# A change to a kernel

A Trainium2 kernel in raw Bass. Each change is traced through the code before it is run; then its result is given, and at the end why.

## The inputs

The reference program's inputs, by name, type and shape:

~~~text
x: float32 [32, 128, 2048]
itok_B_1_7: int32 [32]
itok_B_1_14: int32 [32]
L0_cond_weight: float32 [2048, 2048]
L0_cond_bias: float32 [2048]
L0_cond_lora_a_weights: float32 [8, 16, 2048]
L0_cond_lora_b_weights: float32 [8, 2048, 16]
L0_cond_scaling_factors: float32 [8]
L1_cond_weight: float32 [16, 2048, 2048]
~~~

## The kernel

This version passes the check below.

~~~python
from contextlib import ExitStack
import concourse.bass as bass
from concourse import mybir
F32 = mybir.dt.float32
F32R = mybir.dt.float32r
I32 = mybir.dt.int32
ALU = mybir.AluOpType
P = 128
NB = 32
T = 16
HT = 8
G = 4
NG = 4
NQ = 8
NA = 8
RANK = 16
NW = 16
C1 = 4
PART = (1, 0, 3, 2)
NU = 8
K = 7
LORA_K = (2, 3, 5, 6)
LATE_K = (2, 5, 6)
NRAW = 8
NWS = 4
NS = 6
NOST = 4
LA_AT = 6
KEEP = 4
SAVED = 8.0
IDS = 5 * NB + 3
STEP = 2048.0
WARM = 12
CONST_AT = 14
MM = 0.2267
LEAD = {"W": 8.0, "S": 13.0}
def plan_blocks():
    blocks = []
    held = []
    for g in range(NG):
        for k in range(K):
            if k == 2:
                blocks.append(("LA", g, 1))
            if k == (2 if g else 3):
                blocks.append(("LA", g, 3))
            late = []
            for o in range(HT):
                blocks.append(("W", g, k, o))
                if (k, o) == (0, LA_AT if g else HT - 1):
                    blocks += [("LA", g, 0), ("LA", g, 2)]
                if held:
                    blocks += held
                    held = []
                if k in LATE_K:
                    late.append(("LB", g, k, o))
                    if o:
                        blocks.append(late.pop(0))
            held += late
        for h in range(2):
            for kc in range(C1):
                for u in range(NU):
                    for j in range(3):
                        blocks.append(("S", g, h, kc, u, j))
                        if held:
                            blocks += held
                            held = []
    return blocks
COST = {"W": 24 * MM, "LA": 2.1, "LB": 0.24}
LORA_COST = 0.24
def raws_of(kind, index):
    if kind == "W":
        g, k, o = index
        if g and k in (1, 4, 5, 6):
            return [("scratch", k, o)]
        if not g and o < KEEP and k < 2:
            return [("w0", o + HT, 0), ("w0", o + HT, 1)] if k else [("keep", o)]
        return [[("w0", o, 0)],
                [("w0", o, 0), ("w0", o + HT, 0), ("w0", o + HT, 1)],
                [("w0", o, 1)],
                [("w0", o + HT, 1)],
                [("w0", o + HT, 0), ("w0", o, 0)],
                [("scratch", 1, o), ("w0", o, 1)],
                [("w0", o + HT, 0), ("w0", o + HT, 1)]][k]
    if kind == "X":
        g, k, b = index
        b11, _, b12, b22 = (("x", g, h, b, i) for h in range(2) for i in range(2))
        return [[],
                [b22],
                [],
                [("t2", g, b)],
                [b12, b22],
                [b22],
                [b11, b12]][k]
    if kind == "BS":
        return [("bt",) + index]
    if kind == "S":
        return [("w1",) + index]
    return []
def saved(kind, index):
    return (kind == "W" and index[0] == 0 and index[1] in (1, 4, 5, 6)) or (kind == "X" and index[1] == 1)
def pool_steps(kind, index):
    if kind == "W":
        g, k, o = index
        steps = []
        if g == 0:
            steps = {1: ["omit", "eye"] if o < KEEP else ["sub"], 4: ["sub"], 5: ["sub"], 6: ["add"]}.get(k, [])
        if k in (0, 3) or (g == 0 and k in (4, 6)):
            steps = steps + ["eye"]
        return steps
    if kind == "X":
        return {1: ["minus", "plus"], 3: ["less"], 4: ["sub"], 6: ["sub"]}.get(index[1], [])
    if kind == "S":
        g, h, kc, u, j = index
        return ["eye2"] if u // 2 == PART[kc] else []
    return []
def program(nc, xt, a0, w0, w1, bt, bias, ids, scal, eye, out):
    blocks = plan_blocks()
    at = {b: n for n, b in enumerate(blocks)}
    ts, te, now = [], [], 0.0
    for b in blocks:
        ts.append(now)
        now += COST[b[0]] if b[0] != "S" else (12 if b[5] == 0 else 6) * MM
        now += LORA_COST if b[0] == "W" and b[2] == 3 else 0.0
        te.append(now)
    slots = [b for b in blocks if b[0] in ("W", "S")]
    bs_done = ["LB", "LB"]
    slot_of, prior_of, last, count = {}, {}, [None] * NS, 0
    for n, b in enumerate(slots):
        if b[0] == "S" and slots[n - 1][0] != "S":
            last[NWS:] = [at[bs_done[i], b[1], LORA_K[2 + i], HT - 1] for i in range(2)]
        count = 0 if n and (b[0] == "S") != (slots[n - 1][0] == "S") else count
        slot_of[b] = count % (NS if b[0] == "S" else NWS)
        prior_of[b] = last[slot_of[b]]
        last[slot_of[b]] = at[b[:5] + (2,)] if b[0] == "S" and b[5] == 1 else at[b]
        count += 1
    def half_of(g, k):
        return (g + k) % 2
    def unit_of(g, s):
        return (HT * ((g + 1) % 2) if s < HT else HT * (g % 2)) + s % HT
    def half_done(g, k):
        if k >= 2:
            return at["W", g, k - 2, HT - 1]
        if g == 0:
            return None
        return at["S", g - 1, 1, C1 - 1, 3 if k == 0 else NU - 1, 2]
    def y_done(g, h, u):
        if h == 1:
            return at["S", g, 0, C1 - 1, u, 2]
        return at["W", g, 6 if u >= 4 else 5, HT - 1]
    splits = []
    for n, b in enumerate(slots):
        free = te[prior_of[b]] if prior_of[b] is not None else -100.0
        key = max(free + 0.2, ts[at[b]] - LEAD[b[0]])
        splits.append(((-100.0, -38.5)[n] if n < 2 else key, ts[at[b]], b[0], b[1:]))
    for g in range(NG):
        for k in range(K):
            n = half_done(g, k)
            need = ts[at["LA", g, 1] if k == 2 else at["W", g, k, 0]]
            free = te[n] if n is not None else -42.0 + 45.0 * k
            for b in range(G):
                if g == k == 0:
                    splits += [(-42.0 + b, need, "XH", (0, b)), (-38.0 + b, need, "XH", (1, b))]
                    continue
                key = free + 0.3 + (need - free) * (b + 0.2) / 4.6
                if k == 1:
                    key = ts[at["W", g, 0, 1]] + 4.0 + 9.0 * b
                splits.append((key, need, "X", (g, k, b)))
        for h in range(2):
            for u in range(NU):
                free, need = te[y_done(g, h, u)], ts[at["S", g, h, 0, u, 0]]
                if h == 1:
                    key = free + 3.0
                elif u < 4:
                    key = free + 4.0 + 9.0 * u
                else:
                    key = free + 1.5 + 3.0 * (u - 4)
                splits.append((key, need, "Y", (g, h, u)))
        for i, k in enumerate(LORA_K):
            for q in range(2):
                need = ts[at["W", g, k, 0]]
                splits.append((need - 16.0 + q, need, "BS", (g, i, q)))
    splits.sort()
    splits_key = {(kind, *index): key for key, _, kind, index in splits}
    number = {(kind, *index): n for n, (_, _, kind, index) in enumerate(splits)}
    def x_split(g, k, part=1):
        if g == k == 0:
            return max(number["XH", part, b] for b in range(G))
        return max(number["X", g, k, b] for b in range(G))
    place, prior, landed, raws = [], [], [], {}
    free_at = [-100.0 + i for i in range(NRAW)]
    owner = [None] * (NRAW + KEEP)
    fills = [0] * (NRAW + KEEP)
    saves, save_count = {}, [0] * NRAW
    pool_no, pool_total = {}, 0
    extra = [(-41.0, ("first",))]
    for g in range(NG):
        la_key = 30.2
        if g:
            la_key = te[at["S", g - 1, 1, C1 - 1, NU - 1, 2]] + 8.0
            begin = ts[at["S", g - 1, 1, 0, 0, 0]]
            extra += [(begin + 20.0 + 8.0 * b + 32.0 * n, ("x", g, i, b, 0)) for n, i in enumerate((1, 3, 2))
                      for b in range(G)]
        else:
            extra += [((8.4, 13.0, 18.5, 19.0)[b], ("x", 0, 2, b, 0)) for b in range(G)]
            extra += [(splits_key["W", 0, 1, b] + 1.0, ("x", 0, 3, b, 0)) for b in range(G)]
        extra.append((la_key, ("la", g, 0, (0, 1))))
        if g:
            extra.append((te[at["LA", g, 2]] + 0.6, ("la", g, 1, (0, 1))))
        else:
            extra += [(te[at["LA", g, 2]] + 0.6, ("la", g, 1, (0,))), (te[at["W", g, 2, 0]], ("la", g, 1, (1,)))]
        extra += [(te[at["W", g, 1 if g else 2, 2]] + 4.0 * b, ("x", g, 1, b, 1)) for b in range(G)]
    extra.sort()
    split_of = {}
    for n, (key_, _, kind, index) in enumerate(splits):
        raws[n] = []
        loads = raws_of(kind, index)
        for what in loads:
            if what[0] == "keep":
                k, begin = NRAW + what[1], key_
            else:
                k = min((i for i in range(NRAW) if owner[i] is None or split_of[owner[i]][0] != n),
                        key=lambda i: free_at[i])
                begin = free_at[k] if owner[k] is not None else key_
                final = len(raws[n]) + 1 == len(loads)
                free_at[k] = key_ + (SAVED if final and saved(kind, index) else 1.5 if final else -1.0)
            while extra and extra[0][0] <= begin:
                split_of[len(place)] = (-1, 0, extra.pop(0)[1])
                place.append(None)
                prior.append(None)
                landed.append(0)
            r = len(place)
            split_of[r] = (n, len(raws[n]), what)
            place.append(k)
            prior.append(owner[k] if k < NRAW else None)
            fills[k] += 16 * (2 if what[0] == "bt" else 1)
            landed.append(fills[k])
            raws[n].append((r, what))
            owner[k] = r
        if saved(kind, index):
            k = place[raws[n][-1][0]]
            save_count[k] += 16
            saves[n] = (raws[n][-1][0], save_count[k])
        for step, what in enumerate(pool_steps(kind, index)):
            pool_total += 1
            pool_no[n, step] = pool_total
    dadd_no = {number["W", 0, 1, o]: o + 1 for o in range(HT)}
    def tile_done(g, k, o, part=0):
        return at["LB" if k in (2, 5) or (k == 6 and part) else "W", g, k, o]
    evictions = sorted((te[tile_done(g, k, o, part)], part, (g, k, o, part)) for g in range(NG) for k in range(1, K)
                       for o in range(HT) for part in range(2 if k in (4, 6) else 1))
    ev_no = {what: i + 1 for i, (_, _, what) in enumerate(evictions)}
    def out_no(g, h, kc, b):
        return ((g * 2 + h) * C1 + kc) * G + b
    with ExitStack() as ctx:
        def sb(name, shape, dt=F32):
            return ctx.enter_context(nc.sbuf_tensor(name, shape, dt))
        def sem(name):
            return ctx.enter_context(nc.semaphore(name))
        ops = sb("ops", [P, 2 * HT, 2, 512], F32R)
        cb = sb("cb", [P, 4, HT, 512])
        ws = sb("ws", [P, NS, 2, 1024], F32R)
        raw = sb("raw", [P, NRAW, 1024])
        lows = sb("lows", [P, G * P], F32R)
        ost = sb("ost", [P, NOST, 512])
        eye_s = sb("eye_s", [P, P])
        bias_s = sb("bias_s", [P, T])
        sorted_f = sb("sorted_f", [P, NB])
        order_i = sb("order_i", [1, 4, NB], I32)
        mask = sb("mask", [P, NB])
        tiny = sb("tiny", [NB, 2])
        scal_s = sb("scal_s", [P, 2 * NA])
        first = cb[:, 0].rearrange("p o n -> p (o n)")
        wide = first[0:NB, 0:P]
        ids_i = first[0:NB, 128:128 + IDS].bitcast(I32)
        ids_f = first[0:NB, 384:384 + IDS]
        row_f, index_row = ids_f[:, 0:NB + 1], ids_f[:, NB + 1:2 * NB + 2]
        index_col, id14_col = ids_f[:, 2 * NB + 1:2 * NB + 2], ids_f[:, NB:NB + 1]
        id7_col = ids_f[:, 2 * NB + 2:2 * NB + 3]
        sides = ids_f[:, 2 * NB + 3:4 * NB + 3].rearrange("p (s n) -> p s n", s=2)
        places = ids_f[:, 4 * NB + 3:5 * NB + 3]
        near = first[0:NB, 640:704].rearrange("p (s n) -> p s n", s=2)
        base, pair, key = (first[0:NB, c:c + NB + 1] for c in (704, 740, 776))
        below, put, ones = (first[0:NB, c:c + NB] for c in (812, 844, 876))
        rank, odd_i = first[0:NB, 908:909], first[0:NB, 912:912 + NB + 1].bitcast(I32)
        bank = [ctx.enter_context(nc.psum_tensor(f"acc{i}", [P, 512], F32)) for i in range(8)]
        acca = bank[7]
        s_const = sem("s_const")
        s_eye = sem("s_eye")
        s_ids = sem("s_ids")
        s_ones = sem("s_ones")
        s_key = sem("s_key")
        s_count = sem("s_count")
        s_put = sem("s_put")
        s_order = sem("s_order")
        s_mask = sem("s_mask")
        s_first = [sem(f"s_first{b}") for b in range(G)]
        s_raw = [sem(f"s_raw{i}") for i in range(NRAW + KEEP)]
        s_x = [[sem(f"s_x{i}_{b}") for b in range(G)] for i in range(1, 4)]
        s_la = [sem(f"s_la{j}") for j in range(2)]
        s_save = [sem(f"s_save{i}") for i in range(NRAW)]
        s_pool = sem("s_pool")
        s_dadd = sem("s_dadd")
        s_hi = sem("s_hi")
        s_lo = sem("s_lo")
        s_mm = sem("s_mm")
        s_ev0 = sem("s_ev0")
        s_v = sem("s_v")
        s_low = sem("s_low")
        s_ev1 = sem("s_ev1")
        s_out = [sem(f"s_out{i}") for i in range(NOST)]
        w0_sums = nc.dram_tensor("w0_sums", (4, HT, P, 1024), F32).ap()
        x_sums = nc.dram_tensor("x_sums", (NG, G, P, 1024), F32).ap()
        sum_of = {1: 0, 4: 1, 5: 2, 6: 3}
        def la(j, b, t):
            c = 256 * (b % 2) + 32 * t
            return ost[:, 2 * j + b // 2, c:c + 32]
        def xt_tile(i, b):
            return cb[:, i, 2 * b:2 * b + 2, :].rearrange("p t n -> p (t n)")
        def x_ready(eng, i, b, fill):
            eng.wait_ge(s_x[i - 1][b], 16 * fill)
        def raw_tile(n, i):
            kind, index = splits[n][2:4]
            if raws[n][i][1][0] == "keep":
                return xt_tile(3, index[2])
            t = raw[:, place[raws[n][i][0]], :]
            if kind == "BS":
                return t[0:2 * RANK]
            return t
        def cube(g, h, u):
            return cb[:, 2 * h + u // 4, 2 * u % HT:2 * u % HT + 2, :]
        def bank_of(b):
            if b[0] in ("W", "LB"):
                _, g, k, o = b
                return bank[o % 4] if k == 6 else bank[4 + (HT * k + o) % 3]
            return None
        def acca_of(h, b):
            return (bank[3] if h else acca)[32 * b:32 * b + 32, P * b:P * b + P]
        def l1_bank(h, kc, b):
            return bank[(0 if (h * C1 + kc) % 2 else 4) + b]
        scalar_tasks, vector_tasks, stores = [], [], []
        for n, (key_, _, kind, index) in enumerate(splits):
            scalar_tasks.append((key_, n, "hi", index))
            vector_tasks.append((key_ + 1.2, n, "lo", index))
            if n in dadd_no:
                vector_tasks.append((key_ - 0.5, n, "dadd", index))
        vector_tasks.append((26.0, 0, "mask", None))
        for g in range(NG):
            vector_tasks.append((te[at["LA", g, 1]] + 0.2, 2 * g, "low", None))
            vector_tasks.append((te[at["W", g, 3, HT - 1]] + 0.2, 2 * g + 1, "low", None))
            for o in range(HT):
                scalar_tasks.append((te[at["W", g, 0, o]] + 0.5, g * HT + o, "ev0", (g, 0, o, 0)))
                for k in range(1, K):
                    for part in range(2 if k in (4, 6) else 1):
                        vector_tasks.append((te[tile_done(g, k, o, part)] + 0.5, part, "ev0", (g, k, o, part)))
            for h in range(2):
                for kc in range(C1):
                    for b in range(G):
                        end = te[at["S", g, h, kc, NU - 1, max(0, b - 1)]]
                        i = out_no(g, h, kc, b)
                        scalar_tasks.append((end + 0.6, i, "ev1", (g, h, kc, b)))
                        stores.append((end + 3.0, i, (g, h, kc, b)))
        scalar_tasks.sort(key=lambda t: t[:2])
        vector_tasks.sort(key=lambda t: t[:2])
        stores.sort()
        def load_order(eng, what, q, first=0, last=G):
            top = (NB, NW, NA, 2)[what]
            lo, hi = (G * q + first, G * q + last) if what < 3 else (q, q + 1)
            _, values = nc.values_load_multi_w_load_instructions(
                order_i[0:1, what, lo:hi], engines=[eng.engine], min_val=0, max_val=top - 1)
            return values
        def load_flags(eng, what, top):
            _, values = nc.values_load_multi_w_load_instructions(
                order_i[0:1, what, 0:NQ], engines=[eng.engine], min_val=0, max_val=top)
            return values
        def load_first(eng, part, b, batch):
            src = xt[bass.ds(batch, 1), 0].rearrange("a p n -> (a p) n")
            cols = slice(512 * part, 512 * part + 512)
            eng.dma_start(xt_tile(1, b)[:, cols], src[:, cols]).then_inc(s_first[b] if part else s_x[0][b], 16)
        block = ctx.enter_context(nc.Block())
        @block.sync
        def _(eng):
            registers = {}
            def order(q, what):
                if (what, q) not in registers:
                    registers.pop((what, q - 4 if what == 0 else q - 2), None)
                    registers[what, q] = load_order(eng, what, q)
                return registers[what, q]
            eng.dma_start(ids_i, ids).then_inc(s_ids, 16)
            eng.dma_start(eye_s[:], eye).then_inc(s_eye, 16)
            def store(i, where):
                g, h, kc, b = where
                batch = order(2 * g + h, 0)[b]
                eng.wait_ge(s_ev1, i + 1)
                eng.dma_start(out[bass.ds(batch, 1), :, PART[kc] * 512:PART[kc] * 512 + 512].rearrange("a p n -> (a p) n"),
                              ost[:, i % NOST, :]).then_inc(s_out[i % NOST], 16)
            stored, ordered, batches = 0, False, []
            for r in range(len(place)):
                n, i, what = split_of[r]
                if prior[r] is not None:
                    m, j, _ = split_of[prior[r]]
                    while stored < len(stores) and stores[stored][0] <= splits[m][0]:
                        store(*stores[stored][1:])
                        stored += 1
                    kind, index = splits[m][2:4]
                    if j + 1 < len(raws[m]):
                        if m in dadd_no and j == len(raws[m]) - 2:
                            eng.wait_ge(s_dadd, dadd_no[m])
                        else:
                            eng.wait_ge(s_pool, pool_no[m, j])
                    else:
                        eng.wait_ge(s_lo, m + 1)
                        if m in saves:
                            eng.wait_ge(s_save[place[r]], saves[m][1])
                if what[0] not in ("w0", "keep", "scratch", "t2") and not ordered:
                    ordered = True
                    eng.wait_ge(s_order, 1)
                if what[0] == "first":
                    for b in range(2):
                        batches.append(load_order(eng, 0, 0, b, b + 1)[0])
                        load_first(eng, 0, b, batches[b])
                    registers[0, 0] = batches + list(load_order(eng, 0, 0, 2, 4))
                    eng.wait_ge(s_x[0][0], 16)
                    for b in range(G):
                        load_first(eng, 1, b, registers[0, 0][b])
                    continue
                if what[0] == "la":
                    _, g, j, sets = what
                    if j:
                        eng.wait_ge(s_mm, at["LA", g, 2] + 1)
                    elif g:
                        while stored < g * len(stores) // NG:
                            store(*stores[stored][1:])
                            stored += 1
                        for i in range(NOST):
                            eng.wait_ge(s_out[i], 16 * (g * NB * C1 // NOST // NG))
                    else:
                        eng.wait_ge(s_order, 4)
                    for h in sets:
                        for b in range(G):
                            src = a0[bass.ds(order(2 * g + h, 2)[b], 1), b % 2, j].rearrange("a p n -> (a p) n")
                            cols = slice(256 * (b % 2), 256 * (b % 2) + 256)
                            eng.dma_start(ost[:, 2 * h + b // 2, cols], src).then_inc(s_la[h], 16)
                    continue
                if n < 0:
                    _, g, i, b, again = what
                    if again:
                        eng.wait_ge(s_pool, pool_no[number["X", g, 1, b], 1])
                        eng.wait_ge(s_mm, at["LA", g, 0] + 1)
                    elif g:
                        eng.wait_ge(s_lo, number["Y", g - 1, i // 2, 4 * (i % 2) + b] + 1)
                    elif i == 3:
                        eng.wait_ge(s_pool, pool_no[number["W", 0, 1, b], 0])
                    h, ih = (1, 1) if again else {1: (0, 0), 2: (1, 0), 3: (0, 1)}[i]
                    src = xt[bass.ds(order(2 * g + h, 0)[b], 1), ih].rearrange("a p n -> (a p) n")
                    eng.dma_start(xt_tile(i, b), src).then_inc(s_x[i - 1][b], 16)
                    continue
                if what[0] == "keep":
                    if what[1] != 1:
                        for o in (0, 1) if what[1] == 0 else (what[1],):
                            eng.dma_start(xt_tile(3, o), w0[o, 0]).then_inc(s_raw[NRAW + o], 16)
                    continue
                dst, done = raw[:, place[r], :], s_raw[place[r]]
                if what[0] == "w0":
                    eng.dma_start(dst, w0[what[1], what[2]]).then_inc(done, 16)
                elif what[0] == "scratch":
                    eng.dma_start(dst, w0_sums[sum_of[what[1]], what[2]]).then_inc(done, 16)
                elif what[0] == "t2":
                    eng.dma_start(dst, x_sums[what[1], what[2]]).then_inc(done, 16)
                elif what[0] == "x":
                    _, g, h, b, ih = what
                    src = xt[bass.ds(order(2 * g + h, 0)[b], 1), ih].rearrange("a p n -> (a p) n")
                    eng.dma_start(dst, src).then_inc(done, 16)
                elif what[0] == "bt":
                    _, g, k, q = what
                    h, oh = k // 2, k % 2
                    for b in range(2):
                        src = bt[bass.ds(order(2 * g + h, 2)[2 * q + b], 1), :, oh * 1024:(oh + 1) * 1024]
                        eng.dma_start(dst[RANK * b:RANK * (b + 1)], src.rearrange("a r n -> (a r) n"))\
                            .then_inc(done, 16)
                else:
                    _, g, h, kc, u, j = what
                    q = 2 * g + h
                    src = w1[bass.ds(order(q, 1)[j + (j > 0)], 1), PART[kc], u].rearrange("a p n -> (a p) n")
                    cond = {"cond": order(q, 3)[0], "cond_hint": False} if j == 2 else {}
                    eng.dma_start(dst, src, **cond).then_inc(done, 16)
                if r == CONST_AT:
                    eng.dma_start(scal_s[:], scal).then_inc(s_const, 16)
                    eng.dma_start(bias_s[:], bias).then_inc(s_const, 16)
            for i in range(stored, len(stores)):
                store(*stores[i][1:])
            for k in range(NOST):
                eng.wait_ge(s_out[k], 16 * (NB * C1 // NOST))
        @block.gpsimd
        def _(eng):
            eng.memset(tiny[:, 0:1], 0.0).then_inc(s_ones, 1)
            eng.memset(ones, 1.0).then_inc(s_ones, 1)
            eng.wait_ge(s_eye, 16)
            for n, (_, _, kind, index) in enumerate(splits):
                steps = pool_steps(kind, index)
                if kind == "X" and index == (0, 1, 0):
                    eng.wait_ge(s_lo, x_split(0, 0) + 1)
                elif kind == "X" and index[1] == 1 and index[2] == 0:
                    eng.wait_ge(s_mm, at["W", index[0], 0, 0] + 1)
                for i, step in enumerate(steps):
                    if step in ("minus", "plus", "less"):
                        g, _, b = index
                        t, c = raw_tile(n, 0), {"plus": 1, "minus": 2, "less": 3}[step]
                        if i:
                            eng.wait_ge(s_pool, pool_no[n, i - 1])
                        else:
                            r = raws[n][0][0]
                            eng.wait_ge(s_raw[place[r]], landed[r])
                        if step == "plus" and not g:
                            eng.wait_ge(s_first[b], 16)
                        x_ready(eng, c, b, 2 * g + 1 if c == 1 else g + 1)
                        x = xt_tile(c, b)
                        if step == "less":
                            eng.tensor_tensor(t, x, t, ALU.subtract).then_inc(s_pool, 1)
                        else:
                            eng.tensor_tensor(t, t, x, ALU.add if c == 1 else ALU.subtract).then_inc(s_pool, 1)
                        continue
                    if step == "omit":
                        r = raws[n][0][0]
                        eng.wait_ge(s_raw[place[r]], landed[r])
                        eng.wait_ge(s_lo, number["W", 0, 0, index[2]] + 1)
                        t = raw_tile(n, 0)
                        eng.tensor_tensor(t, t, xt_tile(3, index[2]), ALU.subtract).then_inc(s_pool, 1)
                        continue
                    if step in ("sub", "add"):
                        for j in range(2):
                            if not (i and j == 0):
                                r = raws[n][i + j][0]
                                eng.wait_ge(s_raw[place[r]], landed[r])
                        if i:
                            eng.wait_ge(s_pool, pool_no[n, i - 1])
                        a, b = raw_tile(n, i), raw_tile(n, i + 1)
                        eng.tensor_tensor(b, b, a, ALU.subtract if step == "sub" else ALU.add).then_inc(s_pool, 1)
                        continue
                    r = raws[n][-1][0]
                    t = raw_tile(n, len(raws[n]) - 1)
                    if i:
                        eng.wait_ge(s_pool, pool_no[n, i - 1])
                    if not i or n in dadd_no:
                        eng.wait_ge(s_raw[place[r]], landed[r])
                    if step == "eye":
                        v = t[:, P * index[2]:P * index[2] + P]
                        eng.tensor_tensor(v, v, eye_s[:], ALU.add).then_inc(s_pool, 1)
                    else:
                        c = 2 * index[3] % 4
                        for s2 in range(2):
                            v = t[:, 512 * s2 + P * (c + s2):512 * s2 + P * (c + s2) + P]
                            ins = eng.tensor_tensor(v, v, eye_s[:], ALU.add)
                        ins.then_inc(s_pool, 1)
        bs = ws[:, NWS:NS]
        def split_views(n):
            kind, index = splits[n][2:4]
            if kind == "BS":
                g, i, q = index
                src, dst = raw_tile(n, 0), bs[:, i % 2, q, :]
                return [(src, dst[r:r + 32]) for r in (32, 0)], [(src, dst[0:32], dst[64:96])]
            if kind == "Y":
                g, h, u = index
                k = unit_of(g, 2 * u)
                v, hi, lo = cube(g, h, u), ops[:, k:k + 2, 0, :], ops[:, k:k + 2, 1, :]
                return [(v, hi)], [(v, hi, lo)]
            if kind == "XH":
                part, b = index
                t = xt_tile(1, b)[:, 512 * part:512 * part + 512]
                i = 4 * part
                v = t.rearrange("p (t n) -> p t n", t=4)
                hi, lo = (ops[:, i:i + 4, w, P * b:P * b + P] for w in range(2))
                return [(v, hi)], [(v, hi, lo)]
            t = raw_tile(n, len(raws[n]) - 1) if raws[n] else xt_tile(index[1] + 1, index[2])
            if kind == "X":
                g, k, b = index
                i = HT * half_of(g, k)
                v = t.rearrange("p (t n) -> p t n", t=HT)
                hi, lo = (ops[:, i:i + HT, w, P * b:P * b + P] for w in range(2))
            else:
                k = slot_of[(kind,) + index]
                v, hi, lo = t, ws[:, k, 0, :], ws[:, k, 1, :]
            return [(v, hi)], [(v, hi, lo)]
        @block.scalar
        def _(eng):
            eng.wait_ge(s_ones, 1)
            eng.copy(tiny[:, 1:2], tiny[:, 0:1])
            eng.wait_ge(s_order, 1)
            batches = load_order(eng, 0, 0, 2, 4)
            for b in range(2):
                load_first(eng, 0, 2 + b, batches[b])
            for _, n, what, index in scalar_tasks:
                if what == "ev1":
                    g, h, kc, b = index
                    if n >= NOST:
                        eng.wait_ge(s_out[n % NOST], 16 * (n // NOST))
                    eng.wait_ge(s_mm, at["S", g, h, kc, NU - 1, max(0, b - 1)] + 1)
                    eng.copy(ost[:, n % NOST, :], l1_bank(h, kc, b)[:]).then_inc(s_ev1, 1)
                    continue
                if what == "ev0":
                    g, k, o, _ = index
                    if g:
                        eng.wait_ge(s_lo, number["Y", g - 1, 0, o // 2] + 1)
                    elif o == HT - 1:
                        eng.wait_ge(s_mask, 3)
                    eng.wait_ge(s_mm, at["W", g, k, o] + 1)
                    eng.copy(cb[:, 0, o, :], bank_of(("W", g, k, o))[:]).then_inc(s_v, 1)
                    continue
                kind = splits[n][2]
                if n in dadd_no:
                    eng.wait_ge(s_dadd, dadd_no[n])
                elif pool_steps(kind, index):
                    eng.wait_ge(s_pool, pool_no[n, len(pool_steps(kind, index)) - 1])
                elif raws[n]:
                    r = raws[n][-1][0]
                    eng.wait_ge(s_raw[place[r]], landed[r])
                elif kind == "XH":
                    eng.wait_ge(s_first[index[1]] if index[0] else s_x[0][index[1]], 16)
                elif kind == "X":
                    g, k, b = index
                    x_ready(eng, k + 1, b, 2 * g + 1 if k == 0 else g + 1)
                if kind in ("W", "S"):
                    m = prior_of[(kind,) + index]
                    if m is not None:
                        eng.wait_ge(s_mm, m + 1)
                elif kind == "X":
                    m = half_done(*index[:2])
                    if m is not None:
                        eng.wait_ge(s_mm, m + 1)
                elif kind == "Y":
                    g, h, u = index
                    eng.wait_ge(s_mm, y_done(g, h, u) + 1)
                    final = ((g, 2, 2 * u + 1, 0), (g, 4, 2 * u - HT + 1, 1),
                             (g, 6, 2 * u + 1, 0), (g, 6, 2 * u - HT + 1, 1))[2 * h + u // 4]
                    eng.wait_ge(s_ev0, ev_no[final])
                elif kind == "BS":
                    g, i, q = index
                    if i >= 2:
                        eng.wait_ge(s_mm, at["W" if i == 3 else "LB", g, LORA_K[i - 2], HT - 1] + 1)
                    elif g:
                        eng.wait_ge(s_mm, at["S", g - 1, 1, C1 - 1, NU - 1, 1 + i] + 1)
                for src, hi in split_views(n)[0]:
                    ins = eng.copy(hi, src)
                ins.then_inc(s_hi, 1)
                if n in saves:
                    k = place[saves[n][0]]
                    dst = w0_sums[sum_of[index[1]], index[2]] if kind == "W" else x_sums[index[0], index[2]]
                    eng.dma_start(dst, raw[:, k, :]).then_inc(s_save[k], 16)
        @block.vector
        def _(eng):
            eng.wait_ge(s_ids, 16)
            eng.tensor_copy(ids_f, ids_i).then_inc(s_key, 1)
            eng.wait_ge(s_key, 1)
            eng.scalar_tensor_tensor(out=near, in0=row_f[:, 0:NB].unsqueeze(1).to_broadcast([NB, 2, NB]),
                                     scalar=id14_col, in1=sides, op0=ALU.is_equal, op1=ALU.mult).then_inc(s_key, 1)
            eng.scalar_tensor_tensor(out=base, in0=row_f, scalar=float(NB), in1=index_row,
                                     op0=ALU.mult, op1=ALU.add).then_inc(s_key, 1)
            eng.wait_ge(s_count, 1)
            before, after = (acca[0:NB, c:c + NB + 1] for c in (0, NB + 1))
            eng.tensor_copy(odd_i, before).then_inc(s_key, 1)
            eng.wait_ge(s_key, 4)
            eng.tensor_scalar(odd_i, odd_i, 1, None, ALU.bitwise_and).then_inc(s_key, 1)
            eng.wait_ge(s_key, 5)
            eng.scalar_tensor_tensor(out=pair, in0=odd_i, scalar=STEP, in1=after,
                                     op0=ALU.mult, op1=ALU.add).then_inc(s_key, 1)
            eng.wait_ge(s_key, 6)
            eng.scalar_tensor_tensor(out=key, in0=pair, scalar=STEP, in1=base,
                                     op0=ALU.min, op1=ALU.subtract).then_inc(s_key, 1)
            eng.wait_ge(s_key, 7)
            eng.tensor_scalar(below, key[:, 0:NB], key[:, NB:NB + 1], 0.0, ALU.is_gt, ALU.add, accum_out=rank)\
                .then_inc(s_key, 1)
            eng.wait_ge(s_key, 8)
            eng.tensor_scalar(put, places, rank[:, 0:1], None, ALU.is_equal).then_inc(s_key, 1)
            eng.tensor_copy(wide, id7_col.to_broadcast([NB, P])).then_inc(s_key, 1)
            eng.wait_ge(s_put, 1)
            eng.tensor_copy(order_i[:, 0:2, :].rearrange("p k b -> p (k b)"), acca[0:1, 128:128 + 2 * NB])\
                .then_inc(s_order, 1)
            eng.wait_ge(s_put, 2)
            eng.tensor_copy(sorted_f[:], bank[6][:, 0:NB]).then_inc(s_order, 1)
            eng.wait_ge(s_order, 2)
            eng.tensor_copy(order_i[:, 2, :], sorted_f[0:1]).then_inc(s_order, 1)
            quads = order_i[:, 1, :].rearrange("p (q b) -> p q b", b=G)
            eng.tensor_tensor(order_i[:, 3, 0:NQ], quads[:, :, 2], quads[:, :, 3], ALU.not_equal)\
                .then_inc(s_order, 1)
            idsb_f = sorted_f[:]
            for _, n, what, index in vector_tasks:
                if what == "mask":
                    eng.wait_ge(s_const, 32)
                    pick = cb[:, 0, HT - 1, 0:NB * NA].rearrange("p (b a) -> p b a", a=NA)
                    eng.tensor_tensor(pick, idsb_f.unsqueeze(2).to_broadcast([P, NB, NA]),
                                      scal_s[:, NA:2 * NA].unsqueeze(1).to_broadcast([P, NB, NA]), ALU.is_equal)\
                        .then_inc(s_mask, 1)
                    eng.wait_ge(s_mask, 1)
                    eng.tensor_tensor(pick, pick, scal_s[:, 0:NA].unsqueeze(1).to_broadcast([P, NB, NA]), ALU.mult)\
                        .then_inc(s_mask, 1)
                    eng.wait_ge(s_mask, 2)
                    eng.tensor_reduce(mask[:], pick, mybir.AxisListType.X, ALU.add).then_inc(s_mask, 1)
                    eng.wait_ge(s_mask, 3)
                    continue
                if what == "dadd":
                    eng.wait_ge(s_pool, pool_no[n, len(pool_steps("W", (0, 1, index[2]))) - 1])
                    r = raws[n][-1][0]
                    eng.wait_ge(s_raw[place[r]], landed[r])
                    a, b = raw_tile(n, len(raws[n]) - 2), raw_tile(n, len(raws[n]) - 1)
                    eng.tensor_tensor(b, b, a, ALU.add).then_inc(s_dadd, 1)
                    continue
                if what == "low":
                    g, i = n // 2, n % 2
                    eng.wait_ge(s_mm, at["LA", g, 2 * i + 1] + 1)
                    if n:
                        eng.wait_ge(s_mm, at["W", g, 3, HT - 1] + 1 if i else at["LB", g - 1, 6, HT - 1] + 1)
                    for b in range(G):
                        rows, cols = slice(32 * b, 32 * b + 32), slice(P * b, P * b + P)
                        for to in (0, 64):
                            ins = eng.tensor_scalar(lows[to:to + 32, cols], acca_of(i, b),
                                                    mask[rows, G * n + b:G * n + b + 1], None, ALU.mult)
                    ins.then_inc(s_low, 1)
                    eng.wait_ge(s_low, 2 * n + 1)
                    for b in range(G):
                        rows, cols = slice(32 * b, 32 * b + 32), slice(P * b, P * b + P)
                        ins = eng.scalar_tensor_tensor(
                            out=lows[32:64, cols], in0=acca_of(i, b), scalar=mask[rows, G * n + b:G * n + b + 1],
                            in1=lows[0:32, cols], op0=ALU.mult, op1=ALU.subtract)
                    ins.then_inc(s_low, 1)
                    continue
                if what == "ev0":
                    g, k, o, part = index
                    acc = bank_of(("W", g, k, o))[:]
                    c11, c21, c12, c22 = (cb[:, i, o, :] for i in range(4))
                    lo_bias, hi_bias = bias_s[:, o:o + 1], bias_s[:, HT + o:HT + o + 1]
                    if k in (1, 2):
                        eng.wait_ge(s_v, g * HT + o + 1)
                    if g and (k, part) in ((1, 0), (3, 0), (4, 0)):
                        h, u = {1: (1, 0), 3: (0, 4), 4: (1, 4)}[k]
                        eng.wait_ge(s_lo, number["Y", g - 1, h, u + o // 2] + 1)
                    if k in (3, 4, 5):
                        eng.wait_ge(s_ev0, ev_no[g, 1, o, 0] if k == 3 else ev_no[g, k - 1, o, 0])
                    if k == 2:
                        eng.wait_ge(s_ev0, ev_no[g, 1, o, 0])
                    if k == 6:
                        eng.wait_ge(s_ev0, ev_no[g, 4, o, 0] if part else ev_no[g, 5, o, 0])
                    eng.wait_ge(s_mm, tile_done(g, k, o, part) + 1)
                    if k == 1:
                        ins = eng.tensor_tensor(c12, acc, c11, ALU.add)
                    elif k == 2:
                        ins = eng.scalar_tensor_tensor(out=c11, in0=acc, scalar=lo_bias, in1=c11,
                                                       op0=ALU.add, op1=ALU.add)
                    elif k == 3:
                        ins = eng.scalar_tensor_tensor(out=c21, in0=acc, scalar=hi_bias, in1=c12,
                                                       op0=ALU.add, op1=ALU.add)
                    elif k == 4 and part == 0:
                        ins = eng.tensor_tensor(c22, acc, c12, ALU.add)
                    elif k == 4:
                        ins = eng.tensor_tensor(c21, acc, c21, ALU.add)
                    elif k == 5:
                        ins = eng.scalar_tensor_tensor(out=c12, in0=acc, scalar=lo_bias, in1=c12,
                                                       op0=ALU.add, op1=ALU.add)
                    elif part == 0:
                        ins = eng.tensor_tensor(c12, acc, c12, ALU.add)
                    else:
                        ins = eng.scalar_tensor_tensor(out=c22, in0=acc, scalar=hi_bias, in1=c22,
                                                       op0=ALU.add, op1=ALU.add)
                    ins.then_inc(s_ev0, 1)
                    continue
                eng.wait_ge(s_hi, n + 1)
                for src, hi, lo in split_views(n)[1]:
                    ins = eng.tensor_tensor(lo, src, hi, ALU.subtract)
                ins.then_inc(s_lo, 1)
        @block.tensor
        def _(eng):
            eng.wait_ge(s_ones, 2)
            eng.wait_ge(s_key, 2)
            for side in range(2):
                c = (NB + 1) * side
                eng.matmul(acca[0:NB, c:c + NB], ones, near[:, side, :], start=True, stop=True)
                ins = eng.matmul(acca[0:NB, c + NB:c + NB + 1], near[:, side, :], ones[:, 0:1], start=True, stop=True)
            ins.then_inc(s_count, 1)
            eng.wait_ge(s_key, 9)
            eng.matmul(acca[0:1, 128:128 + NB], index_col, put, start=True, stop=True)
            eng.matmul(acca[0:1, 128 + NB:128 + 2 * NB], id14_col, put, start=True, stop=True).then_inc(s_put, 1)
            eng.wait_ge(s_key, 10)
            eng.matmul(bank[6][:, 0:NB], wide, put, start=True, stop=True).then_inc(s_put, 1)
            eng.wait_ge(s_hi, 1)
            for i in range(WARM):
                eng.matmul(bank[0][:], ws[:, 0, 0, 0:P], ws[:, 0, 0, 0:512], start=True, stop=True)
            for blk in blocks:
                if blk == ("W", 0, 0, 2):
                    eng.wait_ge(s_order, 4)
                    differ = load_flags(eng, 3, 1)
                if blk[0] == "LA":
                    _, g, i = blk
                    h, ih = i // 2, i % 2
                    for b in range(G):
                        if g == i == 0:
                            eng.wait_ge(s_first[b], 16)
                        c, fill = ((1, 2 * g + 1), (3, g + 1), (2, g + 1), (1, 2 * g + 2))[i]
                        x_ready(eng, c, b, fill)
                    eng.wait_ge(s_la[h], 16 * G * (2 * g + ih + 1))
                    if i == 0 and g:
                        eng.wait_ge(s_ev1, out_no(g - 1, 1, 2, 3) + 1)
                    elif i == 2 and g:
                        eng.wait_ge(s_ev1, out_no(g - 1, 1, 3, 3) + 1)
                    for t in range(HT):
                        for b in range(G):
                            ins = eng.matmul(acca_of(h, b), la(h, b, t), xt_tile(c, b)[:, P * t:P * t + P],
                                             start=(ih == 0 and t == 0), stop=(ih == 1 and t == HT - 1),
                                             tile_position=(0, 32 * b))
                    ins.then_inc(s_mm, 1)
                elif blk[0] == "W":
                    _, g, k, o = blk
                    n, h, acc = slot_of[blk], HT * half_of(g, k), bank_of(blk)[:]
                    if o == 0 and k not in (2, 5) and (g or k):
                        eng.wait_ge(s_lo, x_split(g, k) + 1)
                    eng.wait_ge(s_lo, number[blk] + 1)
                    if g == k == o == 0:
                        for part in range(2):
                            for o2 in range(2):
                                if o2 and not part:
                                    eng.wait_ge(s_lo, number["W", 0, 0, 1] + 1)
                                n, acc = slot_of["W", 0, 0, o2], bank_of(("W", 0, 0, o2))[:]
                                for w, v in ((0, 0), (1, 0), (0, 1)):
                                    if w == o2 == 0:
                                        eng.wait_ge(s_lo if v else s_hi, x_split(0, 0, part) + 1)
                                    for t in range(4 * part, 4 * part + 4):
                                        ins = eng.matmul(acc, ws[:, n, w, P * t:P * t + P], ops[:, t, v, :],
                                                         start=(w == v == t == 0), stop=(v == 1 and t == HT - 1))
                                if part:
                                    ins.then_inc(s_mm, 1)
                        continue
                    if g == k == 0 and o == 1:
                        continue
                    if k == 6:
                        if o >= 4:
                            eng.wait_ge(s_ev0, ev_no[g, 6, o - 4, 1])
                        elif g:
                            eng.wait_ge(s_ev1, out_no(g - 1, 1, 3, o) + 1)
                    elif k == 0 and o < 3:
                        if g:
                            eng.wait_ge(s_ev1, out_no(g - 1, 1, 2, o) + 1)
                    else:
                        k2, o2 = (HT * k + o - 3) // HT, (HT * k + o - 3) % HT
                        if k2 == 0:
                            eng.wait_ge(s_v, g * HT + o2 + 1)
                        else:
                            eng.wait_ge(s_ev0, ev_no[g, k2, o2, 1 if k2 == 4 else 0])
                    for t in range(HT):
                        wh, wl = ws[:, n, 0, P * t:P * t + P], ws[:, n, 1, P * t:P * t + P]
                        xh, xl = ops[:, h + t, 0, :], ops[:, h + t, 1, :]
                        eng.matmul(acc, wh, xh, start=(t == 0), stop=False)
                        eng.matmul(acc, wh, xl, start=False, stop=False)
                        if t == HT - 1 and k == 3:
                            i = LORA_K.index(k)
                            if o == 0:
                                eng.wait_ge(s_lo, max(number["BS", g, i, q] for q in range(2)) + 1)
                            for q in range(2):
                                cols = slice(2 * P * q, 2 * P * q + 2 * P)
                                eng.matmul(acc[:, cols], bs[0:96, i % 2, q, P * o:P * o + P], lows[0:96, cols],
                                           start=False, stop=False)
                        ins = eng.matmul(acc, wl, xh, start=False, stop=(t == HT - 1))
                    ins.then_inc(s_mm, 1)
                elif blk[0] == "LB":
                    _, g, k, o = blk
                    acc, i = bank_of(blk)[:], LORA_K.index(k)
                    if o == 0:
                        eng.wait_ge(s_lo, max(number["BS", g, i, q] for q in range(2)) + 1)
                        eng.wait_ge(s_low, 4 * g + 2 * (i // 2) + 2)
                    if k == 6:
                        eng.wait_ge(s_ev0, ev_no[g, 6, o, 0])
                    for q in range(2):
                        cols = slice(2 * P * q, 2 * P * q + 2 * P)
                        ins = eng.matmul(acc[:, cols], bs[0:96, i % 2, q, P * o:P * o + P], lows[0:96, cols],
                                         start=False, stop=True, skip_group_check=True)
                    ins.then_inc(s_mm, 1)
                else:
                    _, g, h, kc, u, j = blk
                    c = h * C1 + kc
                    if u == 0:
                        for b in ((0, 1), (2,), (3,))[j]:
                            if c >= 2:
                                eng.wait_ge(s_ev1, out_no(g, (c - 2) // C1, (c - 2) % C1, b) + 1)
                            elif c == 1:
                                eng.wait_ge(s_ev0, ev_no[g, 6, 4 + b, 1])
                            elif b < 3:
                                eng.wait_ge(s_ev0, ev_no[g, 5, 5 + b, 0])
                            else:
                                eng.wait_ge(s_low, 4 * g + 4)
                    if kc == 0 and j == 0:
                        eng.wait_ge(s_lo, number["Y", g, h, u] + 1)
                    eng.wait_ge(s_lo, number[blk] + 1)
                    n = slot_of[blk]
                    for s2 in range(2):
                        unit = unit_of(g, 2 * u) + s2
                        wh, wl = (ws[:, n, w, 512 * s2:512 * s2 + 512] for w in range(2))
                        if j == 2:
                            slot = differ[2 * g + h] + (n - 1)
                            wh, wl = (ws[:, bass.ds(slot, 1), w, 512 * s2:512 * s2 + 512]
                                      .rearrange("p a n -> p (a n)") for w in range(2))
                        for b in ((0, 1), (2,), (3,))[j]:
                            acc = l1_bank(h, kc, b)[:]
                            yh, yl = (ops[:, unit, w, P * b:P * b + P] for w in range(2))
                            begin, end = u == 0 and s2 == 0, u == NU - 1 and s2 == 1
                            eng.matmul(acc, yh, wh, start=begin, stop=False)
                            eng.matmul(acc, yh, wl, start=False, stop=False)
                            ins = eng.matmul(acc, yl, wh, start=False, stop=end)
                    ins.then_inc(s_mm, 1)
def kernel(x, itok_B_1_7, itok_B_1_14, L0_cond_weight, L0_cond_bias, L0_cond_lora_a_weights,
           L0_cond_lora_b_weights, L0_cond_scaling_factors, L1_cond_weight):
    import numpy as np
    import concourse.bacc as bacc
    from concourse.bass_utils import run_bass_kernel_spmd as run
    c = np.ascontiguousarray
    x = np.asarray(x)
    at = np.arange(NB)
    quad, lane, id14 = at // G, at % G, np.asarray(itok_B_1_14)
    places = np.where(lane < 2, 2 * quad + lane, NB // 2 + 2 * quad + lane - 2)
    a_t = np.asarray(L0_cond_lora_a_weights).reshape(NA, RANK, 2, HT, P).transpose(0, 2, 4, 3, 1)
    a0 = np.zeros((NA, 2, 2, P, HT, 2 * RANK), np.float32)
    a0[:, 0, :, :, :, :RANK] = a_t
    a0[:, 1, :, :, :, RANK:] = a_t
    arrays = {
        "xt": c(x.reshape(NB, P, 2, HT, P).transpose(0, 2, 4, 3, 1)).reshape(NB, 2, P, HT * P),
        "a0": a0.reshape(NA, 2, 2, P, HT * 2 * RANK),
        "w0": c(np.asarray(L0_cond_weight).reshape(T, P, 2, HT, P).transpose(0, 2, 4, 3, 1)).reshape(T, 2, P, HT * P),
        "w1": c(np.asarray(L1_cond_weight).reshape(NW, C1, 512, NU, 2, P).transpose(0, 1, 3, 5, 4, 2))
        .reshape(NW, C1, NU, P, 1024),
        "bt": c(np.asarray(L0_cond_lora_b_weights).transpose(0, 2, 1)),
        "bias": c(np.asarray(L0_cond_bias).reshape(T, P).T),
        "ids": c(np.hstack([np.tile(id14, (NB, 1)), id14[:, None], np.tile(at, (NB, 1)), at[:, None],
                            np.asarray(itok_B_1_7)[:, None], at[:, None] < at, STEP * (at[:, None] > at),
                            np.tile(places, (NB, 1))]).astype(np.int32)),
        "scal": c(np.broadcast_to(np.concatenate([np.asarray(L0_cond_scaling_factors), np.arange(NA)])
                                  .astype(np.float32), (P, 2 * NA))),
        "eye": np.eye(P, dtype=np.float32),
    }
    nc = bacc.Bacc("TRN2", target_bir_lowering=False, num_devices=1, dynamic_dma_scratch_size=1024)
    aps = {name: nc.dram_tensor(name, a.shape, mybir.dt.from_np(a.dtype), kind="ExternalInput").ap()
           for name, a in arrays.items()}
    o = nc.dram_tensor("out", (NB, P, T * P), F32, kind="ExternalOutput").ap()
    program(nc, **aps, out=o)
    r = run(nc, [arrays], core_ids=[0])
    return r.results[0]["out"]
~~~

## The check

Each version is built for the chip and then run in the instruction-level simulator with its race detector on. The run must end, and the outputs must be finite and agree with the reference within bounds. A version can fail by a data race, a semaphore race, a deadlock, NaN or inf, wrong values, a read of memory that it has not written, or a refusal by the build. The simulator fills memory that was never written with NaN and refuses most reads of bytes that still belong to an earlier tile.

## Change 1, to the kernel above

~~~diff
--- before.py
+++ after.py
@@ -494,6 +494,7 @@
         def _(eng):
             eng.memset(tiny[:, 0:1], 0.0).then_inc(s_ones, 1)
             eng.memset(ones, 1.0).then_inc(s_ones, 1)
+            eng.memset(lows[3 * 32:P, :].bitcast(F32), 0.0).then_inc(s_ones, 1)
             eng.wait_ge(s_eye, 16)
             for n, (_, _, kind, index) in enumerate(splits):
                 steps = pool_steps(kind, index)
@@ -557,7 +558,7 @@
             if kind == "BS":
                 g, i, q = index
                 src, dst = raw_tile(n, 0), bs[:, i % 2, q, :]
-                return [(src, dst[r:r + 32]) for r in (32, 0)], [(src, dst[0:32], dst[64:96])]
+                return [(src, dst[r:r + 32]) for r in (96, 32, 0)], [(src, dst[0:32], dst[64:96])]
             if kind == "Y":
                 g, h, u = index
                 k = unit_of(g, 2 * u)
@@ -853,7 +854,7 @@
                                 eng.wait_ge(s_lo, max(number["BS", g, i, q] for q in range(2)) + 1)
                             for q in range(2):
                                 cols = slice(2 * P * q, 2 * P * q + 2 * P)
-                                eng.matmul(acc[:, cols], bs[0:96, i % 2, q, P * o:P * o + P], lows[0:96, cols],
+                                eng.matmul(acc[:, cols], bs[:, i % 2, q, P * o:P * o + P], lows[:, cols],
                                            start=False, stop=False)
                         ins = eng.matmul(acc, wl, xh, start=False, stop=(t == HT - 1))
                     ins.then_inc(s_mm, 1)
@@ -861,13 +862,15 @@
                     _, g, k, o = blk
                     acc, i = bank_of(blk)[:], LORA_K.index(k)
                     if o == 0:
+                        if g == 0 and k == LORA_K[0]:
+                            eng.wait_ge(s_ones, 3)
                         eng.wait_ge(s_lo, max(number["BS", g, i, q] for q in range(2)) + 1)
                         eng.wait_ge(s_low, 4 * g + 2 * (i // 2) + 2)
                     if k == 6:
                         eng.wait_ge(s_ev0, ev_no[g, 6, o, 0])
                     for q in range(2):
                         cols = slice(2 * P * q, 2 * P * q + 2 * P)
-                        ins = eng.matmul(acc[:, cols], bs[0:96, i % 2, q, P * o:P * o + P], lows[0:96, cols],
+                        ins = eng.matmul(acc[:, cols], bs[:, i % 2, q, P * o:P * o + P], lows[:, cols],
                                          start=False, stop=True, skip_group_check=True)
                     ins.then_inc(s_mm, 1)
                 else:
~~~

### Trace

1. Hunks.
- H1: GpSimd `memset(lows[3 * 32:P, :].bitcast(F32), 0.0)`, partitions 96-127 of `lows`, third increment of `s_ones`.
- H2: the "BS" hi copies go to rows (96, 32, 0) of `bs[:, i % 2, q, :]`, which is `ws` slots 4 and 5; three ScalarE copies instead of two.
- H3: the k == 3 LoRA matmul contracts over 128 partitions of `bs` and `lows` instead of 96.
- H4: TensorE `wait_ge(s_ones, 3)` at LB (0, 2, 0).
- H5: the LB matmuls contract over 128 partitions.

2. Values. The rows of `bs` are hi (0-31), hi (32-63), lo (64-95), hi (96-127). The rows of `lows` are hi, lo, hi, zero. The fourth block is finite times zero, so the sums are unchanged. The source `t[0:2 * RANK]` has 32 partitions and `dst[96:128]` has 32, starting on a quadrant boundary. K = 128 and N = 256 fp32 columns fit one bank.

3. Is `bs[96:128]` written before the read? All three copies precede `ins.then_inc(s_hi, 1)`, which sits on the row-0 copy. VectorE waits `s_hi >= n + 1` and increments `s_lo`; TensorE waits `s_lo >= max(number["BS", ...]) + 1` at o == 0. The Trainium skill, "PSUM — Partial Sum Buffer", states that the ScalarE queue is strict FIFO, so the row-96 copy runs ahead of the signalling one.

4. Does the row-96 copy overwrite bytes still in use? Slots 4 and 5 also hold S weights on all 128 partitions. For g > 0 and i < 2, ScalarE waits `s_mm >= at["S", g - 1, 1, C1 - 1, NU - 1, 1 + i] + 1`. A group has 192 S blocks; the last three have counts 189, 190, 191, slots 3, 4, 5. Slot 4 (j = 1) can also be read by j = 2 through `differ + (n - 1)`.
- i = 0 waits only on j = 1, yet rows 0-95 carry the same exposure. The lo writes of S splits are covered through the matmuls that waited on `s_lo`.
- `need - 16.0 + q` puts the i = 0 split for k = 2 near the end of k = 1's time. X split (g, 1, 0) has key `ts[W, g, 0, 1] + 4`, earlier in ScalarE's order, and waits on `half_done(g, 1)`, which is S (g-1, 1, 3, 7, 2). That closes j = 2.
- For i >= 2 the wait is on the last LB or W reader. S splits refilling slots 4 and 5 wait through `last[NWS:]` on LB (g, 5, 7) and (g, 6, 7).

5. Is `lows[96:128]` written before its first read? In g = 0 the order is W (0,2,0), W (0,2,1), LB (0,2,0), so the first reader is LB (0,2,0), before any W (0,3,o). It waits `s_ones >= 3`, met only when all three memsets finish. The "low" task writes rows 0-95 only, so the zeros persist and no writer overlaps.

6. Do the older waits on `s_ones` still name the right increment? ScalarE waits `>= 1` for `tiny`; TensorE waits `>= 2` for `ones`. All increments come from GpSimd in the order tiny, ones, lows. Could lows complete before `ones` and make 2 early? The Trainium skill, "GPSIMD Engine Reference", says an instruction completes when all eight cores are done, and each core takes instructions in order. Cores 0-1 write `ones`, cores 6-7 write `lows[96:128]`; idle cores still signal, so cores 0-1 signal the third memset only after their share of the second. The page warns only about cross-core data reads, and the three memsets read nothing and write disjoint bytes. The value 2 stays tied to `ones`, as 1 stays tied to `tiny`.

7. Is the new writer legal for a float32r matmul operand? `lows` is `F32R`. Every other writer of a float32r operand (`ops`, `ws`, `lows`) writes through the float32r view: `eng.copy(hi, src)`, `tensor_tensor(lo, ...)`, `tensor_scalar(lows[...])`, `scalar_tensor_tensor(out=lows[32:64, cols], ...)`. H1 writes through an fp32 view, and the matmul reads it as float32r. Zero has the same bits either way, so the values hold. Whether the build demands a float32r-typed producer, the Trainium skill does not say. GpSimd writing SBUF fp32 from partition 96 is a legal engine and memory; `lows` is SBUF.

8. No allocation grows, and no wait is removed. The H4 wait depends on an unconditional early GpSimd instruction, so no cycle forms. The extra copy only delays ScalarE; orders are fixed by the plan.

9. Weighing. The printed lines close the data order, the semaphore meaning and the values. The riskiest new access is the matmul read of `lows[96:128]`, closed by `eng.wait_ge(s_ones, 3)`. The open point is a build refusal of the fp32-view memset feeding a float32r matmul, which no printed line shows. The version should pass.

Verdict before the run: it passes the check (chance of passing: 66 in 100).

### Result

The version failed with a data race.

~~~text
RaceCondition: Serialization hazard (Pool instruction with Q7 core 0 writing SBUF partitions 96-111 then Pool instruction with Q7 core 6 writing SBUF partitions 96-111): the earlier instruction is Pool instruction #7 and engine Pool is only synchronized with Pool instructions through #4 when the current instruction issues; two Q7 cores both reading, or both writing, the same 16 SBUF partitions at the same time can corrupt data and hang the Pool engine (seen on trn2 hardware). Make the Pool engine wait for the earlier instruction's completion before it issues the current one.
Earlier instruction:
I-9716 :  PL Memset out=[dt.float32@lows_set+49152:[[512, 32], [1, 512]]] mode=Const constant=0  update:S[s_ones]++1
Current instruction:
I-9719 :  PL TensorTensor wait:S[s_raw8]>=16 out=[dt.float32@cb_set+12288:[[16384, 128], [1, 128]]] in=[dt.float32@cb_set+12288:[[16384, 128], [1, 128]], dt.float32@eye_s_set:[[128, 128], [1, 128]]] op=AluOpType.add  update:S[s_pool]++1
~~~

## Trying a fix

The message names two Pool writes to partitions 96-111: the earlier, I-9716, Pool instruction #7, is the added `memset(lows[3 * 32:P, :].bitcast(F32), 0.0)`; the current, I-9719, is an `add` of `eye_s` into `cb`. Cores are counted from the operand's start, so core 0 serves 96-111 in the memset, while core 6 serves them in the 128-partition add. Step 6 assigned the memset to cores 6-7. I-9719 waits for `s_raw8`, and `s_eye` was awaited before it; neither covers the memset, so Pool is synchronized only through #4. The older memsets start at partition 0 and keep the ordinary mapping. A repair can make Pool await the memset before wider work. `s_ones >= 3` right after it covers every later Pool instruction; the wait on TensorE cannot order Pool. No other printed Pool operand starts above partition 0.

~~~diff
--- before.py
+++ after.py
@@ -496,4 +496,5 @@
             eng.memset(ones, 1.0).then_inc(s_ones, 1)
             eng.memset(lows[3 * 32:P, :].bitcast(F32), 0.0).then_inc(s_ones, 1)
+            eng.wait_ge(s_ones, 3)
             eng.wait_ge(s_eye, 16)
             for n, (_, _, kind, index) in enumerate(splits):
~~~

All three increments of `s_ones` come from memsets already issued without a wait, so the new Pool wait can always be met and covers the write to `lows` before any `tensor_tensor` starts. No count changes: the values 1, 2 and 3 keep their meaning. The remaining risk is a fault that this stop hid, in the wider `bs` rows or the 128-row matmuls. Their order follows the older rows' waits, so a pass is likely. Chance of passing: 88 in 100.

The patched version passed the check.

The patched version passed, so the check found no second fault behind the race; it was not run on a chip. The added `eng.wait_ge(s_ones, 3)` cures the fault and keeps all of change 1. It gives up only the overlap of the three memsets that raise `s_ones` with later Pool work. H4's own wait on `s_ones` was not tested alone.

## Why change 1 failed

The deciding rule comes from the message: two Q7 cores must not both read, or both write, the same 16 partitions at once, here in different tensors; this can corrupt data and hang the Pool engine, as seen on trn2. The Trainium skill, "GPSIMD Engine Reference", states that consecutive Pool instructions are no barrier between cores. Before the change every Pool operand started at partition 0, so each core kept its own partitions and served them in order.

The trace in hindsight. No step visited the GpSimd `tensor_tensor` that follows the new memset. Step 5 checked the TensorE reader and the "low" writer of `lows`, and step 6 checked the meaning of `s_ones`. Step 9 then named the matmul read of `lows[96:128]` the riskiest new access and the fp32 view the open point, and so passed over the memset's own write.

Step 6 assumed "cores 6-7 write `lows[96:128]`"; cores 0 and 1 do. It closed on "The page warns only about cross-core data reads" and compared the memsets only with each other.

The printed code showed a 32-partition write starting at 96, followed by a 128-partition `tensor_tensor`, with only `s_eye` and `s_raw` waits between them.

Step 6's conclusion on the values 1 and 2 stands, and step 4's counts (192 blocks, slots 3, 4, 5) recount correctly. Step 7's suspected refusal of the fp32 view did not occur, and the patched version keeps that view.

To carry over. When a GpSimd compute instruction is added, count its Q7 cores from the start partition of each operand, and compare them with the cores of the GpSimd compute instructions before and after it. Where two different cores would both read, or both write, the same 16 partitions, in any tensor, check that the later instruction is issued only after a wait or an explicit drain that covers the completion of the earlier one.
